# A change to a kernel

A Trainium2 kernel in raw Bass. Each change is traced through the code before it is run; then its result is given, and at the end why.

## The inputs

From the reference program:

~~~python
kernel_name = 'mk_perceiver_d1_seqx_r8_4116b9'
~~~

The reference program's inputs, by name, type and shape:

~~~text
x: float32 [4, 128, 128]
ctx_1024: float32 [4, 2048, 128]
mask_BxS2_bf1: bool [4, 2048]
L0_xattn_ln1_s: float32 [128]
L0_xattn_ln1_b: float32 [128]
L0_xattn_lnc_s: float32 [128]
L0_xattn_lnc_b: float32 [128]
L0_xattn_Wq: float32 [128, 1024]
L0_xattn_Wkv: float32 [128, 2048]
L0_xattn_null_kv: float32 [2, 64]
L0_xattn_Wo: float32 [1024, 128]
L0_xattn_lno_s: float32 [128]
L0_xattn_lno_b: float32 [128]
L0_attn_Wq: float32 [128, 128]
L0_attn_bq: float32 [128]
L0_attn_Wk: float32 [128, 128]
L0_attn_bk: float32 [128]
L0_attn_Wv: float32 [128, 128]
L0_attn_bv: float32 [128]
L0_attn_Wo: float32 [128, 128]
L0_attn_norm_w: float32 [8]
L0_ffn_ln_g: float32 [128]
L0_ffn_ln_b: float32 [128]
L0_ffn_attn_w: float32 [128, 128]
L0_ffn_attn_b: float32 [128]
L0_ffn_gate_w: float32 [128, 8]
L0_ffn_w1: float32 [8, 128, 512]
L0_ffn_b1: float32 [8, 512]
L0_ffn_w2: float32 [8, 512, 128]
L0_ffn_b2: float32 [8, 128]
L0_ffn_next_w: float32 [128, 128]
L0_ffn_next_b: float32 [128]
~~~

## The kernel

This version passes the check below. Parts that the changes do not touch are left out, as marked.

~~~python
from contextlib import ExitStack
import numpy as np
import concourse.bass as bass
from concourse import mybir
ALU = mybir.AluOpType
ACT = mybir.ActivationFunctionType
AX_X = mybir.AxisListType.X
F32 = mybir.dt.float32
F16 = mybir.dt.float16
U8 = mybir.dt.uint8
P = 128
B = 4
NCTX = 2048
JT = NCTX // P
NT = B * JT
H, DH = 16, 64
HT = H * DH // P
GH = 8
NG = B * H // GH
GW = GH * P
NHEADS = B * H
PAIRS = NG * JT // 2
AHEAD = 9
LATE = NHEADS - AHEAD
SHIFT = 60000.0
QSCALE = H ** -0.5
H2, D2 = 16, 8
E, FF = 8, 512
FT = FF // P
TE = 32
WSCALE = 64.0
W = B * P
(V_LN1S, V_LN1B, V_LNCS, V_LNCB, V_G, V_B, V_AB, V_NK, V_NV, V_B1) = range(10)
V_B2 = V_B1 + E * FT
NVEC = V_B2 + E
R_BQKV, R_NEXTB, R_LNOS, R_LNOB, R_NW = 0, 3 * P, 4 * P, 5 * P, 6 * P
NROW = R_NW + D2
M_AW, M_NEXT, M_ATTN = 0, 4, 5
def build(nc, x, ctx_in, mask, Wq, Wkv, Wo, w1, w2, vectors, spread, squares, rope, out):
    with ExitStack() as ctx:
        def sb(name, shape, dt=F32):
            return ctx.enter_context(nc.sbuf_tensor(name, shape, dt))
        sems = {}
        def S(name):
            if name not in sems:
                sems[name] = ctx.enter_context(nc.semaphore(name))
            return sems[name]
        cx = sb("cx", [P, NT, P])
        ch = sb("ch", [P, NT, P], F16)
        cl = sb("cl", [P, NT, P], F16)
# ... lines 51 to 69 left out
        wo = early[:, 3072:4096].rearrange("p (t n) -> p t n", t=HT)
# ... lines 71 to 73 left out
        wo_sum = w2_sb[:, 2]
# ... lines 75 to 117 left out
        rmask = sb("rmask", [P, JT])
# ... lines 119 to 127 left out
        ps = ctx.enter_context(nc.psum_tensor("ps", [P, 8, 512], F32))
        psf = ps[:, :, :].rearrange("p a n -> p (a n)")
        SC = [psf[:, 0:GW], psf[:, GW:2 * GW]]
        OB = psf[:, 2 * GW:3 * GW]
        MB = psf[:, 3 * GW:4 * GW]
        arena = [t[:, :, :].rearrange("p t d -> p (t d)").bitcast(F32) for t in (ch, cl, cTh, cTl)]
        zs = [a_[:, 0:2048].rearrange("p (h n) -> p h n", h=H) for a_ in (arena[0], arena[2])]
        y3 = arena[0][:, 2048:2560].rearrange("p (b n) -> p b n", b=B)
        yh = arena[0][:, 2560:3072].rearrange("p (b n) -> p b n", b=B)
        x1 = arena[1][:, 0:512].rearrange("p (b n) -> p b n", b=B)
        u = arena[1][:, 512:1024].rearrange("p (b n) -> p b n", b=B)
        x1u = arena[1][:, 1024:1536].rearrange("p (b n) -> p b n", b=B)
# ... lines 140 to 143 left out
        rden = arena[1][:, 2816:2880]
        qk = arena[2][:, 2048:3072]
        vz = arena[3][:, 0:2048]
        cross = arena[3][:, 2048:2560]
# ... lines 148 to 157 left out
        x2 = arena[1][:, 3072:3584].rearrange("p (b n) -> p b n", b=B)
        wnT = arena[1][:, 3584:4096]
        xaT = arena[0][:, 2048:2560]
        xah = arena[0][:, 2560:2816].bitcast(F16)
        xal = arena[0][:, 2816:3072].bitcast(F16)
        hgh = arena[2][:, 0:1024].bitcast(F16)
        hgl = arena[2][:, 1024:2048].bitcast(F16)
        hb = ql[:, :].bitcast(F32)[:, 0:2048]
        hg = ql[:, :].bitcast(F32)[:, 2048:4096]
        yT = arena[0][:, 0:512]
        fo = arena[0][:, 512:1024].rearrange("p (b n) -> p b n", b=B)
        fg = arena[0][:, 1024:1536].rearrange("p (b n) -> p b n", b=B)
        fin = arena[0][:, 1536:2048].rearrange("p (b n) -> p b n", b=B)
        ST_BANK = [4, 5, 5, 7]
        def by_parity(banks):
            return banks.rearrange("p (o j n) -> p o j n", o=2, n=P)
        def head_order(cols):
            return cols.rearrange("p (j o n) -> p o j n", o=2, n=P)
        UNITS = 2 * AHEAD
        QP = H // 2
        pieces = [("Q", k) for k in range(QP)] + [("W", 0), ("W", 1), ("C", 0)]
        opening = pieces[0:2]
        for unit in range(UNITS):
            opening.append(("u", unit))
            if unit % 2 and unit // 2 + 2 < len(pieces):
                opening.append(pieces[unit // 2 + 2])
        opening += pieces[UNITS // 2 + 2:]
        def of_pair(flat, k):
            return flat.rearrange("p (b h n) -> p h b n", b=B, h=H)[:, 2 * k:2 * k + 2]
        def heads_first(banks):
            return banks.rearrange("p (h b n) -> p h b n", h=2, b=B)
        block = ctx.enter_context(nc.Block())
        T, V, A, G = nc.tensor, nc.vector, nc.scalar, nc.gpsimd
        @block.sync
        def _(sp):
            sp.dma_start(vrow, vectors).then_inc(S("vec_in"), 16)
            sp.dma_start(mrow8[:, :], mask.rearrange("b (t p) -> (b t) p", p=P)).then_inc(S("mask_in"), 16)
            sp.dma_start(cx[:, 0:JT // 2, :],
                         ctx_in[0, 0:NCTX // 2].rearrange("(t p) d -> p t d", p=P)).then_inc(S("ctx_in0"), 16)
            sp.dma_start(cx[:, JT // 2:JT, :],
                         ctx_in[0, NCTX // 2:].rearrange("(t p) d -> p t d", p=P)).then_inc(S("ctx_in0"), 16)
            sp.dma_start(aw_in, squares[M_AW:M_NEXT].rearrange("k p n -> p k n")).then_inc(S("aw_in"), 16)
            sp.dma_start(rowb[:, :], spread.partition_broadcast(P)).then_inc(S("row_in"), 16)
            for b in range(1, B):
                sp.dma_start(cx[:, b * JT:(b + 1) * JT, :],
                             ctx_in[b].rearrange("(t p) d -> p t d", p=P)).then_inc(S(f"ctx_in{b}"), 16)
            def rotate(b):
                for n, (dst, src) in enumerate(((cTh, ch), (cTl, cl))):
                    if b == 0:
                        sp.wait_ge(S("lo_split0" if n else "hi_split0"), 1)
                        if n == 0:
                            sp.wait_ge(S("hi_act"), 1)
                    if 2 * b + n:
                        sp.wait_ge(S("cT_ready"), 16 * (2 * b + n))
                    sp.dma_start_transpose(
                        dst[:, b * JT:(b + 1) * JT, :],
                        src[:, b * JT:(b + 1) * JT, :].rearrange("p t d -> p (t d)")).then_inc(S("cT_ready"), 16)
# ... lines 215 to 232 left out
            for g in range(NG - 1):
                sp.wait_ge(S("sums_ready"), g + 2)
                if g == 6:
                    sp.wait_ge(S("den_in"), 16 * 6 * GH)
                with sp.Fori(g * GH, (g + 1) * GH) as h:
                    sp.dma_start(den[:, bass.ds(h, 1)], osum[0:1, bass.ds(h * P, P)]).then_inc(S("den_in"), 16)
            o3 = out.rearrange("b t d -> t b d")
# ... lines 240 to 243 left out
        def _(gp):
            n = [0]
            def step(ins):
                n[0] += 1
                ins.then_inc(S("gp_step"), 1)
                gp.wait_ge(S("gp_step"), n[0])
            step(G.memset(ident[:, :], 0.0))
            step(G.affine_select(out=ident[:, :], in_=ident[:, :], compare_op=ALU.not_equal, fill=1.0,
                                 base=0, pattern=[[-1, P]], channel_multiplier=1))
            step(G.tensor_copy(dmat[:, :], ident[:, :]))
            G.memset(dmat[0:1, 1:P], -1.0).then_inc(S("consts"), 1)
            step(G.memset(causal[:, :], 1.0))
            G.affine_select(out=causal[:, :], in_=causal[:, :], compare_op=ALU.is_ge, fill=0.0,
                            base=0, pattern=[[1, P]], channel_multiplier=-1).then_inc(S("causal"), 1)
            G.memset(wvo[:, :, P:P + 1], 0.0).then_inc(S("wvo_zero"), 1)
            gp.wait_ge(S("wvo_zero"), 1)
            G.memset(wvo[0:1, :, P:P + 1], 1.0).then_inc(S("wvo_pick"), 1)
            step(G.memset(mhalf[:, :], -0.5))
            gp.wait_ge(S("mask_col"), 1)
            gp.wait_ge(S("hi_split0"), 1)
            gp.wait_ge(S("hi_act"), 1)
            x0 = cx[:, 0:JT, :]
            G.tensor_tensor(x0, x0, mv[:, :, 0:1].to_broadcast([P, JT, P]), ALU.subtract).then_inc(S("centred0"), 1)
            for k in range(QP):
                gp.wait_ge(S("q32_ready"), k + 1)
                gp.wait_ge(S("qh_ready"), k + 1)
                for j in range(2):
                    last = G.tensor_tensor(of_pair(ql[:, :], k)[:, j], heads_first(p32[:, k % 2, :])[:, j],
                                           of_pair(qh[:, :], k)[:, j], ALU.subtract)
                last.then_inc(S("ql_ready"), 1)
            gp.wait_ge(S("wo_in"), 16)
            step(G.tensor_tensor(wo_sum[:, :, :], wo[:, 0:4, :], wo[:, 4:8, :], ALU.add))
            step(G.tensor_tensor(wo_sum[:, 0:2, :], wo_sum[:, 0:2, :], wo_sum[:, 2:4, :], ALU.add))
            G.tensor_tensor(wo_sum[:, 0, :], wo_sum[:, 0, :], wo_sum[:, 1, :], ALU.add).then_inc(S("wo_summed"), 1)
            for b in range(1, B):
                def fold(t):
                    w = P // 4
                    while w >= 1:
                        step(G.tensor_tensor(t[:, :, 0:w], t[:, :, 0:w], t[:, :, w:2 * w], ALU.add))
                        w //= 2
                gp.wait_ge(S(f"ctx_in{b}"), 16)
                xt = cx[:, b * JT:(b + 1) * JT, :]
                cht = ch[:, b * JT:(b + 1) * JT, :]
                clt = cl[:, b * JT:(b + 1) * JT, :]
                mt_b = mcol[:, b * JT:(b + 1) * JT]
                step(G.tensor_tensor(gp_sum, xt[:, :, 0:DH], xt[:, :, DH:P], ALU.add))
                fold(gp_sum)
                negmu = gp_col[:, 0, :]
                step(G.tensor_scalar(negmu, gp_sum[:, :, 0], -1.0 / P, 0.0, op0=ALU.mult, op1=ALU.add))
                step(G.tensor_tensor(xt, xt, negmu.unsqueeze(2).to_broadcast([P, JT, P]), ALU.add))
                step(G.tensor_tensor(gp_sq, xt, xt, ALU.mult))
                step(G.tensor_tensor(gp_sum, gp_sq[:, :, 0:DH], gp_sq[:, :, DH:P], ALU.add))
# ... lines 296 to 298 left out
                step(G.tensor_tensor(gp_col[:, 3, :], gp_col[:, 2, :], mt_b, ALU.mult))
                step(G.tensor_tensor(xt, xt, gp_col[:, 3, :].unsqueeze(2).to_broadcast([P, JT, P]), ALU.mult))
                step(G.tensor_copy(cht, xt))
                step(G.tensor_tensor(clt, xt, cht, ALU.subtract))
                step(G.memset(clt[:, :, 0:1], 0.0))
                G.tensor_copy(cht[:, :, 0:1], mt_b.unsqueeze(2)).then_inc(S("c_split"), 1)
            gp.wait_ge(S("c_split"), B - 1)
            gp.wait_ge(S("g_mm"), QP)
            gp.wait_ge(S("wvo_mm"), 2)
            gp.wait_ge(S("c0_mm"), 1)
            for k in range(4):
                gp.wait_ge(S("w_in"), 16 * (k + 1))
                half = slice(4 * (k % 2), 4 * (k % 2) + 4)
                hi, lo = ((w1h, w1l) if k < 2 else (w2h, w2l))
                hi, lo = (w[:, half].rearrange("p e t n -> p (e t n)") for w in (hi, lo))
                step(G.tensor_scalar(w_stage, w_stage, WSCALE, 0.0, op0=ALU.mult, op1=ALU.add))
                step(G.tensor_copy(hi, w_stage))
                G.tensor_tensor(lo, w_stage, hi, ALU.subtract).then_inc(S("w_split"), 1)
            gp.wait_ge(S("sums_ready"), 7)
            G.memset(vz, 0.0).then_inc(S("vz_clear"), 1)
            G.memset(lateh[:, 0, :].bitcast(F32), 0.0).then_inc(S("st_clear"), 1)
            G.tensor_copy(ident16, ident[:, :]).then_inc(S("ident16"), 1)
            def sum_heads(n, b, heads, first):
                gp.wait_ge(S("zs_read"), n)
                w = heads // 2
                while w > 1:
                    step(G.tensor_tensor(zs[b % 2][:, first:first + w], zs[b % 2][:, first:first + w],
                                         zs[b % 2][:, first + w:first + 2 * w], ALU.add))
                    w //= 2
                step(G.tensor_tensor(y3[:, b, :], zs[b % 2][:, first], zs[b % 2][:, first + 1], ALU.add))
                G.tensor_tensor(y3[:, b, :], y3[:, b, :], c0[:, :], ALU.add).then_inc(S("y_gp"), 1)
            def rsqrt(name, s_, dst, src, scale, e, w):
                gp.wait_ge(S(name + "_var"), s_ + 1)
                step(G.tensor_scalar(dst, src, scale, e, op0=ALU.mult, op1=ALU.add))
                G.tensor_tensor(dst, dst, mhalf[:, 0:w], ALU.pow).then_inc(S(name + "_rs"), 1)
            def norm_rs(name, s_, e):
                rsqrt(name, s_, rs2[:, 2 * s_:2 * s_ + 2], mv2[:, 2 * s_:2 * s_ + 2, 1], 1.0, e, 2)
            def cross_part(s_):
                gp.wait_ge(S("rope_ready"), 1)
                gp.wait_ge(S("qkv_ready"), s_ + 1)
                c3 = cross.rearrange("p (m d) -> p m d", d=D2)
                q3 = qk[:, s_ * 512:(s_ + 1) * 512].rearrange("p (m d) -> p m d", d=D2)
                for k in range(2):
                    G.tensor_tensor(c3[:, :, k::2], q3[:, :, 1 - k::2],
                                    sinw[:, k::2].unsqueeze(1).to_broadcast([P, DH, 4]), ALU.mult).then_inc(S("cross"), 1)
            def causal_cut(hb_):
                gp.wait_ge(S("squared"), hb_ + 1)
                pv = patt[:, hb_ % 4, :].rearrange("p (h q) -> p h q", h=GH)
                G.affine_select(out=pv, in_=pv, compare_op=ALU.is_ge, fill=0.0, base=0,
                                pattern=[[0, GH], [1, P]], channel_multiplier=-1).then_inc(S("cut_gp"), 1)
            sum_heads(4, 0, H, 0)
            sum_heads(8, 1, H, 0)
            norm_rs("y", 0, 1e-6)
            norm_rs("x1", 0, 1e-5)
            sum_heads(12, 2, H, 0)
            sum_heads(14, 3, GH, 0)
            cross_part(0)
            norm_rs("y", 1, 1e-6)
            causal_cut(0)
            norm_rs("x1", 1, 1e-5)
            causal_cut(1)
            causal_cut(2)
            cross_part(1)
            causal_cut(3)
            causal_cut(5)
            causal_cut(7)
        @block.scalar
        def _(act):
            act.dma_start(x_sb[:, :, :], x.rearrange("b t d -> t b d")).then_inc(S("x_in"), 16)
            act.dma_start(wq, Wq).then_inc(S("wq_in"), 16)
            act.dma_start(wkv, Wkv).then_inc(S("wkv_in"), 16)
            act.dma_start(wo, Wo.rearrange("(t p) n -> p t n", p=P)).then_inc(S("wo_in"), 16)
            def root(name, dst, src, e, scale=1.0):
                act.wait_ge(S(name + "_var"), 1)
                A.activation(dst, src, ACT.Sqrt, bias=eps[:, e:e + 1], scale=scale).then_inc(S(name + "_sd"), 1)
            root("x", sd2[:, :], mv2[:, :, 1], 3, 1.0 + 1e-6)
            act.wait_ge(S("wqT_mm"), 1)
            A.activation(wqT, OB.rearrange("p (t n) -> p t n", t=HT), ACT.Copy).then_inc(S("wqT_ready"), 1)
            act.wait_ge(S("xnT_mm"), 1)
            A.activation(xnT, ps[:, 6, :], ACT.Identity, bias=col[:, V_LN1B:V_LN1B + 1],
# ... lines 379 to 385 left out
            for t in range(JT // 2):
                last = A.activation(ch[:, t, 1:P], cx[:, t, 1:P], ACT.Identity, bias=nmr[:, t:t + 1], scale=rmask[:, t:t + 1])
            last.then_inc(S("hi_act"), 1)
            act.wait_ge(S("absorb_mm"), 1)
# ... lines 390 to 392 left out
            def queries_hi(k):
                act.wait_ge(S("g_mm"), k + 1)
                A.activation(of_pair(qh[:, :], k), heads_first(SC[k % 2]), ACT.Identity,
                             bias=qbias[:, 0:1]).then_inc(S("qh_ready"), 1)
                if k >= 2:
                    act.wait_ge(S("ql_ready"), k - 1)
                A.activation(p32[:, k % 2, :], SC[k % 2], ACT.Identity, bias=qbias[:, 0:1]).then_inc(S("q32_ready"), 1)
            def row_to_slot(h):
                act.wait_ge(S("m_ready"), h + 1)
                if not (isinstance(h, int) and h == 0):
                    act.wait_ge(S("row_ready"), h * 16)
                act.dma_start(qh[0:1, bass.ds(h * P, P)], mall[:, bass.ds(h, 1)]).then_inc(S("row_ready"), 16)
            for what, k in opening:
                if what == "Q":
                    queries_hi(k)
                elif what == "W":
                    act.wait_ge(S("wvo_mm"), k + 1)
                    A.activation(wvo[:, k * GH:(k + 1) * GH, 0:P].rearrange("p (j o) n -> p o j n", o=2),
                                 by_parity(SC[k]), ACT.Copy).then_inc(S("wvo_ready"), 1)
                elif what == "C":
                    act.wait_ge(S("c0_mm"), 1)
                    A.activation(c0[:, :], ps[:, 0, 0:P], ACT.Copy).then_inc(S("c0_ready"), 1)
                    A.activation(awT[:, :], ps[:, 1, :], ACT.Copy).then_inc(S("c0_ready"), 1)
                elif k % 2 and k >= 3:
                    row_to_slot(k // 2 - 1)
            def exps(s2, pr, with_row=False):
                act.wait_ge(S("qk"), pr * 2 + (s2 + 1))
                if not (isinstance(pr, int) and pr == 0):
                    act.wait_ge(S("pl_ready"), pr * 2 + (s2 - 1))
                A.activation(p32[:, s2, :], SC[s2], ACT.Exp).then_inc(S("p32_ready"), 1)
                if with_row:
                    row_to_slot(pr + (AHEAD - 1))
                if not (isinstance(pr, int) and pr == 0):
                    act.wait_ge(S("av"), pr * 2 + (s2 - 1))
                A.activation(ph[:, s2, :], SC[s2], ACT.Exp).then_inc(S("ph_ready"), 1)
            exps(0, 0, True)
            exps(1, 0)
            with act.Fori(1, LATE) as pr:
                exps(0, pr, True)
                exps(1, pr)
            exps(0, LATE, True)
            act.wait_ge(S("null_arg"), 1)
            A.activation(pnull[:, :], pnull[:, :], ACT.Exp).then_inc(S("pnull"), 1)
            exps(1, LATE)
            def tokens_T(s_, bank):
                act.wait_ge(S("uT_mm"), s_ + 1)
                A.activation(uT[:, s_ * 2 * P:(s_ + 1) * 2 * P], ps[:, bank, 0:2 * P], ACT.Copy).then_inc(S("uT_ready"), 1)
            def squares_of(s_):
                act.wait_ge(S("qkv_ready"), s_ + 1)
                A.activation(qk_sq, qk[:, s_ * 512:(s_ + 1) * 512], ACT.Square).then_inc(S("qk_squared"), 1)
            def root_rms(s_):
                act.wait_ge(S("rms_var"), s_ + 1)
                v = rms[:, s_ * DH:(s_ + 1) * DH]
                A.activation(v, v, ACT.Sqrt, bias=eps[:, 2:3], scale=1.0 / D2).then_inc(S("rms_sd"), 1)
            def second_copies(s_):
                act.wait_ge(S("st_hi"), s_ + 1)
                b2 = slice(2 * s_, 2 * s_ + 2)
                A.activation(st[:, b2, 0, :, 2 * D2:3 * D2], st[:, b2, 0, :, 0:D2], ACT.Copy).then_inc(S("st_copy"), 1)
                A.activation(st[:, b2, 1, :, D2:2 * D2], st[:, b2, 1, :, 0:D2], ACT.Copy).then_inc(S("st_copy"), 1)
            def parts_T(b):
                act.wait_ge(S("stT_mm"), b + 1)
                A.activation(stT[:, b].rearrange("p s g n -> p (s g n)"), ps[:, ST_BANK[b], :].bitcast(F16),
                             ACT.Copy).then_inc(S(f"stT{b}"), 1)
            def values(s_):
                act.wait_ge(S("val_ready"), s_ + 1)
                act.wait_ge(S("vz_clear"), 1)
                vz5 = vz.rearrange("p (b g x) -> p b g x", b=B, g=4)
                v5 = val.rearrange("p (b g j d) -> p b g j d", b=B, g=4, d=D2)
                for k in range(4):
                    A.activation(vz5[:, 2 * s_:2 * s_ + 2, :, k * (32 + D2):k * (32 + D2) + D2],
                                 v5[:, 2 * s_:2 * s_ + 2, :, k, :], ACT.Copy).then_inc(S("vz_ready"), 1)
            def square_pattern(hb_):
                act.wait_ge(S("s2_mm"), hb_ + 1)
                if hb_ >= 4:
                    act.wait_ge(S("z_mm"), hb_ - 3)
                A.activation(patt[:, hb_ % 4, :], SC[hb_ % 2], ACT.Square, scale=wm[:, 2:3]).then_inc(S("squared"), 1)
            for pr in range(LATE + 1, PAIRS):
                exps(0, pr)
                if pr == PAIRS - 2:
                    tokens_T(0, 6)
                exps(1, pr)
            squares_of(0)
            act.wait_ge(S("av"), NG * JT)
            A.activation(osum[:, (NG - 1) * GW + GW // 2:NG * GW], OB[:, GW // 2:GW], ACT.Copy).then_inc(S("last_sums"), 1)
            root_rms(0)
            second_copies(0)
# ... lines 479 to 502 left out
        def _(dve):
            n = [0]
            def step(ins):
                n[0] += 1
                ins.then_inc(S("dve_step"), 1)
            def settle():
                dve.wait_ge(S("dve_step"), n[0])
            def done(ins, name, c=1):
                ins.then_inc(S(name), 1)
                dve.wait_ge(S(name), c)
            def moments(src, name, tiles=range(B)):
                for t in tiles:
                    step(V.bn_stats(stats2[:, t, :], src[:, t, :]))
                settle()
                for t in tiles:
                    step(V.bn_aggr(mv2[:, t, :], stats2[:, t, :]))
                settle()
                dve.sem_inc(S(name + "_var"), 1)
            def one_over(dst, src, name):
                dve.wait_ge(S(name + "_sd"), 1)
                step(V.reciprocal(dst[:, :], src[:, :]))
                settle()
            def normalise(dst, src, r, ready, tiles=range(B)):
                for t in tiles:
                    V.tensor_scalar(dst[:, t, :], src[:, t, :], mv2[:, t, 0:1], r[:, t:t + 1],
                                    op0=ALU.subtract, op1=ALU.mult).then_inc(S(ready), 1)
                dve.wait_ge(S(ready), tiles[-1] + 1)
            for i, e in enumerate((1e-5, 1e-6, float(np.finfo(np.float32).eps), 1e-11, 1e-10)):
# ... lines 531 to 542 left out
            step(V.tensor_copy(lmat[:, 0:1], V_col(col, V_LNCB)))
            V.tensor_scalar(lmat[:, 1:P], dmat[:, 1:P], V_col(col, V_LNCS), None, op0=ALU.mult).then_inc(S("lmat"), 1)
            dve.wait_ge(S("mask_mm"), 1)
            V.tensor_copy(mcol[:, :], ps[:, 7, 0:NT]).then_inc(S("mask_col"), 1)
            one_over(rs2, sd2, "x")
            normalise(xn, x_sb, rs2, "xn_ready")
            step(V.tensor_scalar(nk4[:, :], V_col(col, V_NK), QSCALE, None, op0=ALU.mult))
            V.tensor_scalar(nvb[:, :], ident[:, :], 0.0, V_col(col, V_NV), op0=ALU.mult, op1=ALU.add).then_inc(S("nvb"), 1)
            dve.wait_ge(S("ctx_in0"), 32)
            for t in range(JT):
                step(V.bn_stats(stats[:, t, :], cx[:, t, :]))
            settle()
            for t in range(JT - 1):
# ... lines 556 to 563 left out
            dve.wait_ge(S("mask_col"), 1)
            step(V.tensor_tensor(rmask[:, :], rs[:, :], mcol[:, 0:JT], ALU.mult))
            settle()
            step(V.scalar_tensor_tensor(out=nmr[:, :], in0=mv[:, :, 0], scalar=-1.0, in1=rmask[:, :], op0=ALU.mult, op1=ALU.mult))
            settle()
            dve.sem_inc(S("c_scale"), 1)
            for t in range(JT // 2, JT):
                step(V.tensor_scalar(ch[:, t, 1:P], cx[:, t, 1:P], mv[:, t, 0:1], rmask[:, t:t + 1], op0=ALU.subtract, op1=ALU.mult))
            step(V.tensor_copy(ch[:, 0:JT, 0:1], mcol[:, 0:JT].unsqueeze(2)))
            settle()
            dve.sem_inc(S("hi_split0"), 1)
            dve.wait_ge(S("wvT_raw"), 1)
            V.tensor_scalar(wvT[:, :, 0:1], wvT[:, :, 0:1], V_col(col, V_NV), None,
                            op0=ALU.subtract).then_inc(S("wvT_ready"), 1)
            dve.wait_ge(S("wvT_mm"), 1)
            step(V.memset(absorb[:, :, 0:1], 0.0))
            dve.wait_ge(S("absorb_mm"), 2)
            odd = by_parity(psf[:, 2 * GW:4 * GW])[:, 1]
            step(V.tensor_copy(absorb.rearrange("p (j o) d -> p o j d", o=2)[:, 1, :, 1:P], odd[:, :, 1:P]))
            step(V.tensor_copy(nullm[:, :].rearrange("p (j o) -> p o j", o=2)[:, 1], odd[:, :, 0]))
            settle()
            dve.sem_inc(S("absorb_odd"), 1)
            dve.wait_ge(S("null_mm"), 1)
            done(V.tensor_scalar(nneg[:, :], SC[1][:, 0:NHEADS], -1.0, None, op0=ALU.mult), "nulls")
            dve.wait_ge(S("centred0"), 1)
            x0, cl0 = cx[:, 0:JT, :], cl[:, 0:JT, :]
            step(V.tensor_tensor(x0, x0, rmask[:, :].unsqueeze(2).to_broadcast([P, JT, P]), ALU.mult))
            settle()
            step(V.tensor_tensor(cl0, x0, ch[:, 0:JT, :], ALU.subtract))
            settle()
            V.memset(cl0[:, :, 0:1], 0.0).then_inc(S("lo_split0"), 1)
            def unit_max(h, half, src, m=0):
                dve.wait_ge(S("max_mm"), h * 2 + (half + 1))
                V.tensor_reduce(mx[:, m, half:half + 1], src, op=ALU.max, axis=AX_X, negate=True).then_inc(S("max_read"), 1)
            def head_max(h, m=0):
                dve.wait_ge(S("max_read"), h * 2 + 2)
                V.tensor_tensor(mt[:, :], mx[:, m, 0:1], mx[:, m, 1:2], ALU.min).then_inc(S("mt_ready"), 1)
                dve.wait_ge(S("mt_ready"), h + 1)
                V.scalar_tensor_tensor(out=mall[:, bass.ds(h, 1)], in0=mt[:, :], scalar=SHIFT,
                                       in1=nneg[:, bass.ds(h, 1)], op0=ALU.add, op1=ALU.min).then_inc(S("m_ready"), 1)
            for k in range(UNITS):
                unit_max(k // 2, k % 2, [MB, OB][k % 2], k // 2 % 2)
                if k % 2 == 0 and k:
                    head_max(k // 2 - 1, (k // 2 - 1) % 2)
            head_max(AHEAD - 1, (AHEAD - 1) % 2)
            dve.wait_ge(S("row_in"), 16)
            V.tensor_tensor(xb[:, :, :], x_sb[:, :, :], lnob.unsqueeze(1).to_broadcast([P, B, P]),
                            ALU.add).then_inc(S("xb_ready"), 1)
            dve.sem_inc(S("sums_ready"), 1)
            def lo_part(s2, pr):
                dve.wait_ge(S("ph_ready"), pr * 2 + (s2 + 1))
                V.tensor_tensor(pl[:, s2, :], p32[:, s2, :], ph[:, s2, :], ALU.subtract).then_inc(S("pl_ready"), 1)
            def scale_heads(n):
                dve.wait_ge(S("zh_mm"), n + 1)
                if n == 8:
                    dve.wait_ge(S("y_gp"), 1)
                if n == 12:
                    dve.wait_ge(S("y_gp"), 2)
                V.tensor_tensor(zs[n // 4 % 2][:, n % 4 * 4:n % 4 * 4 + 4], ps[:, 6 + n % 2, :].rearrange("p (h n) -> p h n", h=4),
                                rden[:, 4 * n:4 * n + 4].unsqueeze(2).to_broadcast([P, 4, P]), ALU.mult).then_inc(S("zs_read"), 1)
            def one_over_den(h0, h1, count):
                if count:
                    dve.wait_ge(S("den_in"), 16 * h1)
                step(V.tensor_tensor(den[:, h0:h1], den[:, h0:h1], pnull[:, h0:h1], ALU.add))
                settle()
                step(V.reciprocal(rden[:, h0:h1], den[:, h0:h1]))
                settle()
            def two(s_):
                return range(2 * s_, 2 * s_ + 2)
            def out_norm(s_):
                dve.wait_ge(S("y_gp"), 2 * s_ + 2)
                moments(y3, "y", two(s_))
                for t in two(s_):
                    step(V.scalar_tensor_tensor(out=yh[:, t, :], in0=y3[:, t, :], scalar=mv2[:, t, 0:1], in1=lnos,
                                                op0=ALU.subtract, op1=ALU.mult))
            def residual(s_):
                dve.wait_ge(S("y_rs"), s_ + 1)
                settle()
                for t in two(s_):
                    step(V.scalar_tensor_tensor(out=x1[:, t, :], in0=yh[:, t, :], scalar=rs2[:, t:t + 1], in1=xb[:, t, :],
                                                op0=ALU.mult, op1=ALU.add))
                settle()
                moments(x1, "x1", two(s_))
            def next_norm(s_):
                dve.wait_ge(S("x1_rs"), s_ + 1)
                normalise(u, x1, rs2, "u_ready", two(s_))
            def keep_sum(s_):
                b2 = slice(2 * s_, 2 * s_ + 2)
                step(V.tensor_tensor(x1u[:, b2], x1[:, b2], u[:, b2], ALU.add))
            def rope_tables():
                dve.wait_ge(S("late_in"), 2 * 16)
                step(V.tensor_reduce(wm[:, 0:1], nw, op=ALU.max, axis=AX_X, apply_absolute_value=True))
                settle()
                step(V.tensor_scalar(wm[:, 0:1], wm[:, 0:1], 1e-18, None, op0=ALU.max))
# ... lines 658 to 667 left out
            def rotated(s_):
                return qk_r[:, s_ * 512:(s_ + 1) * 512].rearrange("p (m d) -> p m d", d=D2)
            def rope_cos(s_):
                q = qk[:, s_ * 512:(s_ + 1) * 512]
                dve.wait_ge(S("qkv_mm"), s_ + 1)
                done(V.tensor_tensor(q.rearrange("p (b n) -> p b n", b=2), ps[:, 7, :].rearrange("p (b n) -> p b n", b=2),
                                     bqkv[:, 0:2 * P].unsqueeze(1).to_broadcast([P, 2, 2 * P]), ALU.add), "qkv_ready", s_ + 1)
                step(V.tensor_tensor(rotated(s_), q.rearrange("p (m d) -> p m d", d=D2),
                                     cosw[:, :].unsqueeze(1).to_broadcast([P, DH, D2]), ALU.mult))
            def rope_squares(s_):
                dve.wait_ge(S("val_mm"), s_ + 1)
                V.tensor_tensor(val[:, s_ * 2 * P:(s_ + 1) * 2 * P].rearrange("p (b n) -> p b n", b=2),
                                ps[:, [6, 4][s_], 2 * P:4 * P].rearrange("p (b n) -> p b n", b=2),
                                bqkv[:, 2 * P:3 * P].unsqueeze(1).to_broadcast([P, 2, P]), ALU.add).then_inc(S("val_ready"), 1)
                dve.wait_ge(S("qk_squared"), s_ + 1)
                V.tensor_reduce(rms[:, s_ * DH:(s_ + 1) * DH], qk_sq.rearrange("p (m d) -> p m d", d=D2), op=ALU.add,
                                axis=AX_X).then_inc(S("rms_var"), 1)
            def rope_sum(s_):
                rr = rotated(s_)
                r = rms[:, s_ * DH:(s_ + 1) * DH]
                dve.wait_ge(S("cross"), 2 * s_ + 2)
                settle()
                step(V.tensor_tensor(rr, rr, cross.rearrange("p (m d) -> p m d", d=D2), ALU.add))
                dve.wait_ge(S("rms_sd"), s_ + 1)
                step(V.reciprocal(r, r))
                settle()
                step(V.tensor_tensor(rr, rr, r.unsqueeze(2).to_broadcast([P, DH, D2]), ALU.mult))
                settle()
            def rope_parts(s_):
                dve.wait_ge(S("st_clear"), 1)
                b2 = slice(2 * s_, 2 * s_ + 2)
                r5 = qk_r.rearrange("p (b s h d) -> p b s h d", b=B, s=2, h=H2)[:, b2]
                s5 = st[:, b2]
                done(V.tensor_copy(st.rearrange("p b s h c -> p (b s h) c")[:, s_ * DH:(s_ + 1) * DH, 0:D2], rotated(s_)), "st_hi", s_ + 1)
                V.tensor_tensor(s5[:, :, 0, :, D2:2 * D2], r5[:, :, 0], s5[:, :, 0, :, 0:D2], ALU.subtract).then_inc(S("st_lo"), 1)
                V.tensor_tensor(s5[:, :, 1, :, 2 * D2:3 * D2], r5[:, :, 1], s5[:, :, 1, :, 0:D2], ALU.subtract).then_inc(S("st_lo"), 1)
            def pair(pr, with_max=True, sums_of=None, scaled=None, mid=(), end=()):
                h = pr + AHEAD
                if with_max:
                    unit_max(h, 0, MB)
                lo_part(0, pr)
                for f, s_ in mid:
                    f(s_)
                if scaled is not None:
                    scale_heads(2 * scaled)
                if sums_of is not None:
                    dve.wait_ge(S("av"), sums_of * JT + JT)
                    V.tensor_copy(osum[:, bass.ds(sums_of * GW, GW)], OB).then_inc(S("sums_ready"), 1)
                if with_max:
                    unit_max(h, 1, MB)
                    head_max(h)
                if scaled is not None:
                    scale_heads(2 * scaled + 1)
                lo_part(1, pr)
                for f, s_ in end:
                    f(s_)
            pair(0)
            with dve.Fori(0, NG - 2) as g:
                with dve.Fori(1, 8) as p:
                    pair(g * 8 + p)
                pair(g * 8 + 8, sums_of=g)
            for pr in range(8 * (NG - 2) + 1, LATE):
                pair(pr)
            dve.wait_ge(S("m_ready"), NHEADS)
            done(V.tensor_tensor(pnull[:, :], mall[:, :], nneg[:, :], ALU.subtract), "null_arg")
            def first_den(_):
                dve.wait_ge(S("pnull"), 1)
                one_over_den(0, 48, 1)
            mids = {LATE: [(first_den, 0)], LATE + 5: [(out_norm, 0)], LATE + 6: [(next_norm, 0)], LATE + 8: [(rope_cos, 0)]}
            ends = {LATE + 5: [(residual, 0)], LATE + 6: [(keep_sum, 0)]}
            for pr in range(LATE, PAIRS):
                pair(pr, with_max=False, sums_of=NG - 2 if pr == 8 * (NG - 1) else None,
                     scaled=pr - LATE if pr < LATE + 7 else None, mid=mids.get(pr, ()), end=ends.get(pr, ()))
                if pr == LATE + 2:
                    rope_tables()
# ... lines 743 to 745 left out
            dve.wait_ge(S("av"), NG * JT)
            V.tensor_copy(osum[:, (NG - 1) * GW:(NG - 1) * GW + GW // 2], OB[:, 0:GW // 2]).then_inc(S("sums_ready"), 1)
            rope_sum(0)
            dve.wait_ge(S("zh_mm"), 15)
            set_ = ps[:, 0:4, 0:2 * (P + 1)].rearrange("p a (c n) -> p a c n", c=2)
            last8 = slice(NHEADS - GH, NHEADS)
            step(V.tensor_copy(den[:, last8].rearrange("p (a c) -> p a c", c=2), set_[:, :, :, P]))
            settle()
            one_over_den(NHEADS - GH, NHEADS, 0)
            zv = zs[1][:, GH:2 * GH].rearrange("p (a c) n -> p a c n", c=2)
            for c in range(2):
                rb = rden[:, last8].rearrange("p (a c) -> p a c", c=2)[:, :, c:c + 1].to_broadcast([P, 4, P])
                step(V.tensor_tensor(zv[:, :, c, :], set_[:, :, c, 0:P], rb, ALU.mult))
            settle()
            dve.sem_inc(S("zs_last"), 1)
            step(V.tensor_reduce(y_part, zs[1][:, GH:2 * GH].rearrange("p h n -> p n h"), op=ALU.add, axis=AX_X))
            settle()
            dve.wait_ge(S("y_gp"), B)
# ... lines 764 to 781 left out
            for hb_ in (4, 6):
                dve.wait_ge(S("squared"), hb_ + 1)
                pv = patt[:, hb_ % 4, :].rearrange("p (h q) -> p h q", h=GH)
                V.tensor_tensor(pv, pv, causal[:, :].unsqueeze(1).to_broadcast([P, GH, P]), ALU.mult).then_inc(S("cut_dve"), 1)
            dve.wait_ge(S("z_mm"), 8)
            done(V.tensor_copy(zT, ps[:, 6, :]), "zT_ready")
# ... lines 788 to 799 left out
            done(V.tensor_copy(xah, xaT), "xah_ready")
            V.tensor_tensor(xal, xaT, xah, ALU.subtract).then_inc(S("xal_ready"), 1)
            def gelu_lo(c):
                dve.wait_ge(S("hg_ready"), 2 * c + 2)
                V.tensor_tensor(hgl[:, c * 512:(c + 1) * 512], hg[:, c * 512:(c + 1) * 512],
                                hgh[:, c * 512:(c + 1) * 512], ALU.subtract).then_inc(S("hgl_ready"), 1)
            for c in range(4):
                dve.wait_ge(S("h_mm"), c + 1)
# ... lines 808 to 828 left out
        def _(pe):
            def mm(o, a, b_, start=True, stop=True, **k):
                return T.matmul(o, a, b_, start=start, stop=stop, **k)
            pe.wait_ge(S("consts"), 1)
# ... lines 833 to 867 left out
            def queries(k):
                if k == 1:
                    pe.wait_ge(S("nulls"), 1)
                if k >= 2:
                    pe.wait_ge(S("q32_ready"), k - 1)
                for j in range(2):
                    last = mm(SC[k % 2][:, j * W:(j + 1) * W], absorb[:, 2 * k + j, :], xnT)
                last.then_inc(S("g_mm"), 1)
            def value_output(k):
                pe.wait_ge(S("q32_ready"), QP - 1 + k)
                if k == 0:
                    pe.wait_ge(S("wvT_ready"), 1)
                    pe.wait_ge(S("wo_in"), 16)
                for odd in range(2):
                    r = slice(odd * DH, (odd + 1) * DH)
                    for h in range(odd, GH, 2):
                        t = (k * GH + h) // 2
                        last = mm(by_parity(SC[k])[:, odd, h // 2, :], wvT[r, t, :], wo[r, t, :])
                last.then_inc(S("wvo_mm"), 1)
            def constants():
                pe.wait_ge(S("wvo_ready"), 1)
                pe.wait_ge(S("nvb"), 1)
                pe.wait_ge(S("wo_summed"), 1)
                mm(ps[:, 0, 0:P], nvb[:, :], wo_sum[:, 0, :])
                pe.wait_ge(S("aw_in"), 16)
                for k in range(4):
                    last = T.transpose(ps[:, 1, k * P:(k + 1) * P], aw_in[:, k, :], ident[:, :])
                last.then_inc(S("c0_mm"), 1)
            cTh_flat = cTh[:, :, :].rearrange("p t d -> p (t d)")
            def max_unit(h, half, dst):
                for c in range(2):
                    last = mm(dst[:, c * 512:(c + 1) * 512], qh[:, bass.ds(h * P, P)],
                              cTh_flat[:, bass.ds((h & 48) * P + (half * 1024 + c * 512), 512)])
                last.then_inc(S("max_mm"), 1)
            for what, k in opening:
# ... lines 903 to 908 left out
                else:
# ... lines 910 to 912 left out
                    if k >= 2:
                        pe.wait_ge(S("max_read"), k - 1)
                    max_unit(k // 2, k % 2, [MB, OB][k % 2])
            pe.wait_ge(S("cT_ready"), 32)
            pe.wait_ge(S("row_ready"), GH * 16)
            pe.wait_ge(S("ql_ready"), QP)
            pe.wait_ge(S("wvo_ready"), 2)
            pe.wait_ge(S("c0_ready"), 2)
            def qk(s2, pr):
                first = isinstance(pr, int) and pr == 0
                if not first:
                    pe.wait_ge(S("ph_ready"), pr * 2 + (s2 - 1))
                tile = (pr & 48) + (pr & 7) * 2 + s2
                q0 = (pr & 56) * P
                for kk, (wt, qs) in enumerate(((cTh, qh), (cTh, ql), (cTl, qh))):
                    for c in range(2):
                        last = mm(SC[s2][:, c * 512:(c + 1) * 512],
                                  wt[:, :, :].rearrange("p t d -> p (t d)")[:, bass.ds(tile * P, P)],
                                  qs[:, bass.ds(q0 + c * 512, 512)], start=kk == 0, stop=kk == 2)
                last.then_inc(S("qk"), 1)
            def av(s2, pr, start=False, stop=False):
                pe.wait_ge(S("pl_ready"), pr * 2 + (s2 + 1))
                if start:
                    pe.wait_ge(S("sums_ready"), (pr >> 3) + 1)
                tile = (pr & 48) + (pr & 7) * 2 + s2
                for kk, (wt, pp) in enumerate(((ch, ph), (ch, pl), (cl, ph))):
                    for c in range(2):
                        last = mm(OB[:, c * 512:(c + 1) * 512],
                                  wt[:, :, :].rearrange("p t d -> p (t d)")[:, bass.ds(tile * P, P)],
                                  pp[:, s2, c * 512:(c + 1) * 512],
                                  start=start and kk == 0, stop=stop and kk == 2)
                last.then_inc(S("av"), 1)
            def head_unit(pr, half):
                h = pr + AHEAD
                pe.wait_ge(S("max_read"), h * 2 + half)
                if half == 0:
                    pe.wait_ge(S("cT_ready"), (h >> 4) * 32 + 16)
                max_unit(h, half, MB)
            def late_work(n):
                if n < 14:
                    if n >= 2:
                        pe.wait_ge(S("zs_read"), n - 1)
                    else:
                        pe.wait_ge(S("max_read"), 2 * NHEADS)
                    if n == 12:
                        pe.wait_ge(S("sums_ready"), NG)
                    for k in range(4 * n, 4 * n + 4):
                        last = mm(ps[:, 6 + n % 2, k % 4 * P:(k % 4 + 1) * P], osum[:, k * P:(k + 1) * P], wvo[:, k % H, 0:P])
                    last.then_inc(S("zh_mm"), 1)
                elif n == 14:
                    pe.wait_ge(S("zs_read"), 13)
                    tokens_T(0, 6)
                elif n == 15:
                    pe.wait_ge(S("zs_read"), 14)
                    project(0, 6)
            def tokens_T(s_, bank):
                for b in range(2):
                    pe.wait_ge(S("u_ready"), 2 * s_ + b + 1)
                    last = T.transpose(ps[:, bank, b * P:(b + 1) * P], u[:, 2 * s_ + b, :], ident[:, :])
                last.then_inc(S("uT_mm"), 1)
            def project(s_, bank):
                pe.wait_ge(S("uT_ready"), s_ + 1)
                for b in range(2):
                    last = mm(ps[:, 7, b * 2 * P:(b + 1) * 2 * P], uT[:, (2 * s_ + b) * P:(2 * s_ + b + 1) * P], awT[:, 0:2 * P])
                last.then_inc(S("qkv_mm"), 1)
                for b in range(2):
                    last = mm(ps[:, bank, (2 + b) * P:(3 + b) * P], uT[:, (2 * s_ + b) * P:(2 * s_ + b + 1) * P], awT[:, 2 * P:3 * P])
                last.then_inc(S("val_mm"), 1)
            def pair(pr, prev, with_max=True, start=False, stop=False, late=None):
                qk(0, pr)
                if prev is not None:
                    av(0, prev, start=start)
                if with_max:
                    head_unit(pr, 0)
                if late is not None:
                    late_work(2 * late)
                qk(1, pr)
                if prev is not None:
                    av(1, prev, stop=stop)
                if with_max:
                    head_unit(pr, 1)
                if late is not None:
                    late_work(2 * late + 1)
            pair(0, None)
            with pe.Fori(0, NG - 2) as g:
                p1 = g * 8 + 1
                pair(p1, p1 - 1, start=True)
                with pe.Fori(2, 8) as p:
                    pr = g * 8 + p
                    pair(pr, pr - 1)
                p8 = g * 8 + 8
                pe.wait_ge(S("row_ready"), p8 * 16 + 128)
                pe.wait_ge(S("cT_ready"), (p8 >> 4) * 32 + 32)
                pair(p8, p8 - 1, stop=True)
            for pr in range(8 * (NG - 2) + 1, PAIRS):
                if pr == 8 * (NG - 1):
                    pe.wait_ge(S("row_ready"), NHEADS * 16)
                pair(pr, pr - 1, with_max=pr < LATE, start=pr % 8 == 1, stop=pr % 8 == 0,
                     late=pr - LATE if pr >= LATE else None)
            av(0, PAIRS - 1)
            av(1, PAIRS - 1, stop=True)
            pe.wait_ge(S("sums_ready"), NG + 1)
            for k in range(GH):
                if k == GH // 2:
                    pe.wait_ge(S("last_sums"), 1)
                last = mm(ps[:, k // 2, k % 2 * (P + 1):(k % 2 + 1) * (P + 1)],
                          osum[:, (NHEADS - GH + k) * P:(NHEADS - GH + k + 1) * P], wvo[:, GH + k, :])
            last.then_inc(S("zh_mm"), 1)
            def parts_T(b):
                for s_ in range(2):
                    for q4 in range(4):
                        at = (s_ * 4 + q4) * P
                        last = T.transpose(ps[:, ST_BANK[b], :].bitcast(F16)[:, at:at + P],
                                           st[:, b, s_, 4 * q4:4 * q4 + 4, :].rearrange("p h c -> p (h c)"), ident16)
                last.then_inc(S("stT_mm"), 1)
# ... lines 1028 to 1121 left out
def V_col(col, i):
    return col[:, i:i + 1]
_X, _A, _F = "L0_xattn_", "L0_attn_", "L0_ffn_"
def _layout(inputs):
    def get(name):
        return np.ascontiguousarray(inputs[name])
# ... lines 1128 to 1138 left out
def _rope_constants():
    inv = (1.0 / np.float32(10000.0) ** (np.arange(0, D2, 2, dtype=np.float32) / np.float32(D2))).astype(np.float32)
    freqs = np.outer(np.arange(P, dtype=np.float32), inv).astype(np.float32)
    emb = np.concatenate([freqs, freqs], -1)
    sign = np.tile(np.array([-1.0, 1.0], np.float32), D2 // 2)
    return np.concatenate([np.cos(emb), np.sin(emb) * sign], -1).astype(np.float32)
def kernel(**inputs):
    import concourse.bacc as bacc
    from concourse.bass_utils import run_bass_kernel_spmd
    nc = bacc.Bacc("TRN2", target_bir_lowering=False, num_devices=1)
    arrays, args = {}, []
    for name, a in _layout(inputs).items():
        arrays[f"in_{name}"] = a
        args.append(nc.dram_tensor(f"in_{name}", a.shape, mybir.dt.from_np(a.dtype), kind="ExternalInput").ap())
    args.append(nc.dram_tensor("out_0", (B, P, P), F32, kind="ExternalOutput").ap())
    build(nc, *args)
    r = run_bass_kernel_spmd(nc, [arrays], core_ids=[0])
    return r.results[0]["out_0"]
~~~

## The check

Each version is built for the chip and then run in the instruction-level simulator with its race detector on. The run must end, and the outputs must be finite and agree with the reference within bounds. A version can fail by a data race, a semaphore race, a deadlock, NaN or inf, wrong values, a read of memory that it has not written, or a refusal by the build. The simulator fills memory that was never written with NaN and refuses most reads of bytes that still belong to an earlier tile.

## Change 1, to the kernel above

~~~diff
--- before.py
+++ after.py
@@ -173,7 +173,7 @@
             return banks.rearrange("p (o j n) -> p o j n", o=2, n=P)
         def head_order(cols):
             return cols.rearrange("p (j o n) -> p o j n", o=2, n=P)
-        UNITS = 2 * AHEAD
+        UNITS = 2 * GH
         QP = H // 2
         pieces = [("Q", k) for k in range(QP)] + [("W", 0), ("W", 1), ("C", 0)]
         opening = pieces[0:2]
@@ -264,6 +264,8 @@
             gp.wait_ge(S("hi_act"), 1)
             x0 = cx[:, 0:JT, :]
             G.tensor_tensor(x0, x0, mv[:, :, 0:1].to_broadcast([P, JT, P]), ALU.subtract).then_inc(S("centred0"), 1)
+            gp.wait_ge(S("centred0"), 1)
+            G.tensor_tensor(x0, x0, rmask[:, :].unsqueeze(2).to_broadcast([P, JT, P]), ALU.mult).then_inc(S("centred0"), 1)
             for k in range(QP):
                 gp.wait_ge(S("q32_ready"), k + 1)
                 gp.wait_ge(S("qh_ready"), k + 1)
@@ -354,8 +356,8 @@
             sum_heads(14, 3, GH, 0)
             cross_part(0)
             norm_rs("y", 1, 1e-6)
+            norm_rs("x1", 1, 1e-5)
             causal_cut(0)
-            norm_rs("x1", 1, 1e-5)
             causal_cut(1)
             causal_cut(2)
             cross_part(1)
@@ -425,8 +427,9 @@
                 if not (isinstance(pr, int) and pr == 0):
                     act.wait_ge(S("av"), pr * 2 + (s2 - 1))
                 A.activation(ph[:, s2, :], SC[s2], ACT.Exp).then_inc(S("ph_ready"), 1)
-            exps(0, 0, True)
+            exps(0, 0)
             exps(1, 0)
+            row_to_slot(GH)
             with act.Fori(1, LATE) as pr:
                 exps(0, pr, True)
                 exps(1, pr)
@@ -585,13 +588,6 @@
             dve.sem_inc(S("absorb_odd"), 1)
             dve.wait_ge(S("null_mm"), 1)
             done(V.tensor_scalar(nneg[:, :], SC[1][:, 0:NHEADS], -1.0, None, op0=ALU.mult), "nulls")
-            dve.wait_ge(S("centred0"), 1)
-            x0, cl0 = cx[:, 0:JT, :], cl[:, 0:JT, :]
-            step(V.tensor_tensor(x0, x0, rmask[:, :].unsqueeze(2).to_broadcast([P, JT, P]), ALU.mult))
-            settle()
-            step(V.tensor_tensor(cl0, x0, ch[:, 0:JT, :], ALU.subtract))
-            settle()
-            V.memset(cl0[:, :, 0:1], 0.0).then_inc(S("lo_split0"), 1)
             def unit_max(h, half, src, m=0):
                 dve.wait_ge(S("max_mm"), h * 2 + (half + 1))
                 V.tensor_reduce(mx[:, m, half:half + 1], src, op=ALU.max, axis=AX_X, negate=True).then_inc(S("max_read"), 1)
@@ -603,13 +599,17 @@
                                        in1=nneg[:, bass.ds(h, 1)], op0=ALU.add, op1=ALU.min).then_inc(S("m_ready"), 1)
             for k in range(UNITS):
                 unit_max(k // 2, k % 2, [MB, OB][k % 2], k // 2 % 2)
+                if k == 1:
+                    dve.wait_ge(S("centred0"), 2)
+                    step(V.tensor_tensor(cl[:, 0:JT, :], cx[:, 0:JT, :], ch[:, 0:JT, :], ALU.subtract))
+                    settle()
+                    V.memset(cl[:, 0:JT, 0:1], 0.0).then_inc(S("lo_split0"), 1)
                 if k % 2 == 0 and k:
                     head_max(k // 2 - 1, (k // 2 - 1) % 2)
-            head_max(AHEAD - 1, (AHEAD - 1) % 2)
+            head_max(GH - 1, (GH - 1) % 2)
             dve.wait_ge(S("row_in"), 16)
             V.tensor_tensor(xb[:, :, :], x_sb[:, :, :], lnob.unsqueeze(1).to_broadcast([P, B, P]),
                             ALU.add).then_inc(S("xb_ready"), 1)
-            dve.sem_inc(S("sums_ready"), 1)
             def lo_part(s2, pr):
                 dve.wait_ge(S("ph_ready"), pr * 2 + (s2 + 1))
                 V.tensor_tensor(pl[:, s2, :], p32[:, s2, :], ph[:, s2, :], ALU.subtract).then_inc(S("pl_ready"), 1)
@@ -721,7 +721,15 @@
                 lo_part(1, pr)
                 for f, s_ in end:
                     f(s_)
-            pair(0)
+            for k in range(2 * GH, 2 * GH + 2):
+                unit_max(k // 2, k % 2, [MB, OB][k % 2])
+            head_max(GH)
+            lo_part(0, 0)
+            for k in range(2 * GH + 2, 2 * GH + 4):
+                unit_max(k // 2, k % 2, [MB, OB][k % 2])
+            dve.sem_inc(S("sums_ready"), 1)
+            head_max(AHEAD)
+            lo_part(1, 0)
             with dve.Fori(0, NG - 2) as g:
                 with dve.Fori(1, 8) as p:
                     pair(g * 8 + p)
@@ -993,7 +1001,11 @@
                     head_unit(pr, 1)
                 if late is not None:
                     late_work(2 * late + 1)
-            pair(0, None)
+            for s2 in range(2):
+                qk(s2, 0)
+                for k in range(2 * GH + 2 * s2, 2 * GH + 2 * s2 + 2):
+                    pe.wait_ge(S("max_read"), k - 1)
+                    max_unit(k // 2, k % 2, [MB, OB][k % 2])
             with pe.Fori(0, NG - 2) as g:
                 p1 = g * 8 + 1
                 pair(p1, p1 - 1, start=True)
~~~

### Trace

1. The hunks in order.
 - Constants: `UNITS` goes from `2 * AHEAD` = 18 to `2 * GH` = 16. This resizes `opening`, which the PE and ACT streams walk, and the DVE loop `for k in range(UNITS)`.
 - GpSimd: an added in-place multiply of `x0` (cx, tiles 0..15) by `rmask`; `centred0` now reaches 2.
 - GpSimd: `norm_rs("x1", 1, 1e-5)` moves before `causal_cut(0)`.
 - ACT: `exps(0, 0, True)` becomes `exps(0, 0)`, and `row_to_slot(GH)` follows `exps(1, 0)` (semaphores `m_ready`, `row_ready`; buffer `qh` row 0).
 - DVE: the `cl0` block with its `centred0` wait is removed before the unit loop; a shortened form goes in after unit 1 (`cl`, `lo_split0`).
 - DVE: `head_max(AHEAD - 1, ...)` becomes `head_max(GH - 1, ...)`; `sem_inc(S("sums_ready"))` leaves that place.
 - DVE: `pair(0)` is written out as units 16..19 with `head_max(GH)`, `sums_ready`, `head_max(AHEAD)` and two `lo_part`s.
 - PE: `pair(0, None)` becomes `qk` plus `max_unit` for units 16..19 on MB and OB.

2. The new `opening` by hand. `pieces` has 8 Q, 2 W and 1 C, 11 entries. It starts with Q0, Q1. Unit 1 appends pieces[2], unit 3 pieces[3], and unit 15 pieces[9] = W1. The tail `pieces[UNITS // 2 + 2:]` = pieces[10:] = C0. Every piece appears once, and C0 now comes from the tail instead of from unit 17. Is bank 0/1 free for C0? `constants` still waits `wvo_ready` >= 1, which follows ACT's copy of SC[0]. The pieces close.

3. GpSimd's added multiply. Is `rmask` complete? `gp.wait_ge(S("hi_split0"), 1)` precedes it, and DVE raises that after `rmask` was settled. Has ACT finished reading the uncentred `cx`? `hi_act` is waited on as well. The subtract and the multiply touch the same bytes, and `gp.wait_ge(S("centred0"), 1)` stands between them, so the data-dependent pair is ordered. Operands are F32 in SBUF, legal for GpSimd.

4. DVE's moved split. `dve.wait_ge(S("centred0"), 2)` covers both GpSimd instructions. `ch` tiles 0..7 come from ACT; GpSimd passed `hi_act` before it raised `centred0`, so the read is ordered through it. The subtract into `cl` is settled before the column-0 memset, which raises `lo_split0`. Could the move starve unit 0 or 1 of its input? Those units read `cTh`, whose first rotation waits `hi_split0` and `hi_act`, not `lo_split0`. No cycle arises here: GpSimd reaches the multiply without waiting on any unit, and SP's low rotation simply comes after unit 1.

5. DVE's loop, k = 0..15. k = 2 calls `head_max(0)`, k = 4 calls `head_max(1)`, and k = 14 calls `head_max(6)`. The line after the loop calls `head_max(7, 1)`. So `m_ready` reaches 8, heads 0..7. The written-out block supplies `head_max(8)` and `head_max(9)`, after which the loop's `pair(1)` starts with h = 10. The maxima lose no head.

6. ACT's rows, by the same hand count. The line is `elif k % 2 and k >= 3:` with `row_to_slot(k // 2 - 1)`. Over units 0..15: k = 3 gives row 0, k = 5 row 1, k = 7 row 2, k = 9 row 3, k = 11 row 4, k = 13 row 5, k = 15 row 6. Before the change, k = 17 gave row 7, and `exps(0, 0, True)` gave row 0 + AHEAD - 1 = 8. Who issues row 7 now? After `opening`, ACT runs `exps(0, 0)` with no row, `exps(1, 0)`, `row_to_slot(GH)` = row 8, and then rows pr + 8 = 9 and up. Row 7 is issued nowhere in ACT.

7. Could an unprinted line raise `row_ready` in its place? In the passing code, ACT issues rows 0..7 in the opening and 8..63 in `exps` (pr = 0..55), 64 DMAs of 16 each, which equals PE's `pe.wait_ge(S("row_ready"), NHEADS * 16)` exactly. Row h itself waits `h * 16`, which is exactly the h rows before it. The ACT region from `queries_hi` through those exps is printed whole, and no hunk adds another increment. So at the end of the opening `row_ready` stands at 7 * 16 = 112.

8. Which wait meets that number first? After its opening, PE executes `pe.wait_ge(S("row_ready"), GH * 16)` = 128, before any `qk`. The Trainium skill's DMA page says a DMA's completion adds 16 in all to its semaphore, so seven completed DMAs give 112 and never 128. PE stops there.

9. Can another engine free PE? ACT, after the C piece, enters `exps(0, 0)`, whose first line is `act.wait_ge(S("qk"), pr * 2 + (s2 + 1))` = 1. `qk` is raised only by PE's `qk()`, which sits behind the stopped wait. So ACT never reaches `row_to_slot(GH)`. Even if it did, that call would itself wait `row_ready` >= 8 * 16 = 128 with 112 present. DVE finishes heads 0..7 and `xb`, then waits in `unit_max(8, 0, MB)` for `max_mm` >= 17; PE has issued 16 units and is stopped. SP's `osum` loop waits `sums_ready` >= 2, and DVE has not yet raised it even once. Nothing outstanding can add to `row_ready`.

10. The remaining hunks, briefly. PE's units 16..19 wait `max_read` >= 15..18, two units behind, matching the MB/OB alternation. DVE raises `sums_ready` only after unit 19, the last read of OB, so the first `av` start would be held off OB. GpSimd's `norm_rs` move waits on `x1_var` 2; part of its producer's call sequence is left out. None of these is reached, since all lie beyond the stop.

11. Weighing. The split of context 0 is ordered and finite as far as the printed lines go, and no earlier race was found. The missing row 7 is certain on every schedule, because it is a count and not a timing: 112 against 128, with PE waiting for ACT's row and ACT waiting for PE's `qk`. The forecast is a run that never ends, stopped at the end of the opening before the first score matmul of the pair stage.

Verdict before the run: it deadlocks (chance of passing: 3 in 100).

### Result

The version deadlocked.

~~~text
DeadlockException: Deadlock detected!
simulate(): machine quiescent with 28 timeline(s) still parked — deadlock:
  core 0 I-1043: parked on SemWait { wait: SyncWait { sync_type: semaphore, id: 214, ant_name: Some("max_mm"), wait_mode: sem_ge_imm, wait_value: Some(17), wait_reg: None }, receive_overhead_ns: 7 }
  core 0 I-1715: parked on SemWait { wait: SyncWait { sync_type: semaphore, id: 168, ant_name: Some("row_ready"), wait_mode: sem_ge_imm, wait_value: Some(128), wait_reg: None }, receive_overhead_ns: 12 }
  core 0 I-473: parked on SemWait { wait: SyncWait { sync_type: semaphore, id: 119, ant_name: Some("sums_ready"), wait_mode: sem_ge_imm, wait_value: Some(7), wait_reg: None }, receive_overhead_ns: 35 }
[cut]
~~~

## Trying a fix

Steps 6 to 9 found this fault: I-1715 is PE's `row_ready` wait for 128, against 112, and I-1043 is DVE's `max_mm` wait for 17. The repair must issue row 7 before `exps(0, 0)`, whose `qk` wait needs PE past that line.

~~~diff
--- before.py
+++ after.py
@@ -428,4 +428,5 @@
                     act.wait_ge(S("av"), pr * 2 + (s2 - 1))
                 A.activation(ph[:, s2, :], SC[s2], ACT.Exp).then_inc(S("ph_ready"), 1)
+            row_to_slot(GH - 1)
             exps(0, 0)
             exps(1, 0)
~~~

`head_max(GH - 1, ...)` brings `m_ready` to 8 without needing `qk`, so row 7 can go out and bring `row_ready` to 128. Rows 8, 9 to 62 and 63 follow once each, 64 in all. The `ql` subtraction has finished with head 7, since `queries_hi(7)` waited for `ql_ready` 6. The written-out units 16 to 19 also close by count. The remaining risk is the moved norm and `sums_ready`, whose users are partly left out. Chance of passing: 88 in 100.

The patched version stopped with an error in the simulator.

~~~text
RuntimeError: Attempt to read from psum tensor ps but that data is in the middle of an accumulation group. 
~~~

### A second try, on top of the first

The first fault is gone: the deadlock report does not return, and a second fault that it hid now shows. The message names `ps` but no bank. `OB` fits. DVE's unit 19 reads `OB` in a `tensor_reduce`, and the change puts the standalone `dve.sem_inc(S("sums_ready"), 1)` right behind it. That increment does not wait for the read to finish. PE passes `(pr >> 3) + 1` = 1 and lets `av(0, 0, start=True)` open its group in `OB`, which stays open until pair 8, while unit 19 may still be reading. Before the change, `head_max(AHEAD - 1, ...)` waited for `max_read` 18, the last opening read, ahead of the increment. The repair needs `max_read` 20 first; `head_max(AHEAD)` already waits for 9 * 2 + 2 = 20, so the increment belongs behind it.

~~~diff
--- before.py
+++ after.py
@@ -729,6 +729,6 @@
             for k in range(2 * GH + 2, 2 * GH + 4):
                 unit_max(k // 2, k % 2, [MB, OB][k % 2])
+            head_max(AHEAD)
             dve.sem_inc(S("sums_ready"), 1)
-            head_max(AHEAD)
             lo_part(1, 0)
             with dve.Fori(0, NG - 2) as g:
~~~

All four written-out reads then complete before `sums_ready` reaches 1, so the first `av` group cannot open over unit 19. `head_max(AHEAD)` waits only for `max_read` 20 and `mt_ready` 10, both supplied by DVE from units PE issues before its first `av`, so no cycle arises. Later `sums_ready` increments ride on the copies themselves and keep their counts. A fault in the left-out late stage remains possible, chiefly around the moved norm. Chance of passing: 88 in 100.

The patched version passed the check.

The run bears out both patches together, and the check found no fault in the left-out lines; the patched version was not run on a chip. The last patch cures the second fault: the read of unit 19 is complete before `sums_ready` reaches 1. The increment now also follows `mt_ready` 10, slightly more order than the read needs. Nothing of the change's aim is given up, and no printed line shows another place to mend. The `norm_rs` move was tested only with the rest, so it is not proven alone.

## Why change 1 failed

The rule of the first fault is the code's count against its wait; the DMA page's increment of 16 per DMA agrees. Before the change, unit 17 of the opening issued the missing row. A chip would hang too, since its semaphore would also stop at 112.

The second fault has its own rule, from the Trainium skill's PSUM page: a sequencer instruction waits for earlier engine instructions to be dispatched, not to complete. A standalone increment therefore needs in front of it a wait that passes only once the last read is complete, or an explicit drain; an increment attached to that read needs neither.

The trace in hindsight. The forecast was right. Step 6 decided it by counting rows 0..6, and step 8 set the total against PE's wait. One point of step 10 is false: `dve.sem_inc(S("sums_ready"), 1)` stands after unit 19's `tensor_reduce`, but no wait for that instruction's `max_read` stands between them, so the first `av` start was not held off OB. The stopped run never reached this second fault; the run of the first try did. Step 7's total recounts: rows 0..7 and 8..63 make 64, matching `NHEADS * 16`. The first result settles that no left-out line raises `row_ready` to its wait, and that no earlier race was reported. Step 10 rested partly on left-out lines for the `norm_rs` move; the patched version keeps that move and passed, so it did not fail there.

To carry over. When a constant that sizes an opening loop shrinks, list each index the loop issued as a side effect and find who issues the dropped ones; compare the semaphore's new total with the first wait on it. When a standalone increment moves, check that a wait for the completion of the last access it announces, or an explicit drain behind that access, still stands before it, or attach the increment to that access.
